# A change to a kernel

A Trainium2 kernel in raw Bass. Each change is traced through the code before it is run; then its result is given, and at the end why.

## The inputs

From the reference program:

~~~python
kernel_name = 'mk_gnn_resnorm_d4_gnn_r32_5cd20b'
~~~

The reference program's inputs, by name, type and shape:

~~~text
x: float32 [3125, 64]
src: int32 [103125]
dst: int32 [103125]
edge_attr_3: float32 [103125, 3]
edge_attr_32: float32 [103125, 32]
L0_gnn_W1: float32 [64, 64]
L0_gnn_a_src1: float32 [4, 16]
L0_gnn_a_dst1: float32 [4, 16]
L0_gnn_b1: float32 [64]
L0_gnn_W2: float32 [64, 64]
L0_gnn_a_src2: float32 [1, 64]
L0_gnn_a_dst2: float32 [1, 64]
L0_gnn_b2: float32 [64]
L1_gnn_q1_w: float32 [64, 64]
L1_gnn_q1_b: float32 [64]
L1_gnn_k1_w: float32 [64, 64]
L1_gnn_k1_b: float32 [64]
L1_gnn_v1_w: float32 [64, 64]
L1_gnn_v1_b: float32 [64]
L1_gnn_e1_w: float32 [32, 64]
L1_gnn_s1_w: float32 [64, 64]
L1_gnn_s1_b: float32 [64]
L1_gnn_q2_w: float32 [64, 64]
L1_gnn_q2_b: float32 [64]
L1_gnn_k2_w: float32 [64, 64]
L1_gnn_k2_b: float32 [64]
L1_gnn_v2_w: float32 [64, 64]
L1_gnn_v2_b: float32 [64]
L1_gnn_e2_w: float32 [32, 64]
L1_gnn_s2_w: float32 [64, 64]
L1_gnn_s2_b: float32 [64]
L1_gnn_skip_w: float32 [128, 64]
L1_gnn_skip_b: float32 [64]
L2_gnn_Wd1: float32 [3, 64]
L2_gnn_bd1: float32 [64]
L2_gnn_g1: float32 [64]
L2_gnn_b1: float32 [64]
L2_gnn_Wd2: float32 [64, 64]
L2_gnn_bd2: float32 [64]
L2_gnn_g2: float32 [64]
L2_gnn_b2: float32 [64]
L2_gnn_W1: float32 [64, 64]
L2_gnn_W2: float32 [64, 64]
L2_gnn_W3: float32 [64, 64]
~~~

## The kernel

This version passes the check below. Parts that the changes do not touch are left out, as marked.

~~~python
import numpy as np
import concourse.bass as bass
from concourse import mybir
from contextlib import ExitStack
N, E, D = 3125, 103125, 64
NP, NT = 125, 25
T = 128
J = 4
W = J * T
G = 102
U = 3
B = 6
assert B % U == 0 and G % B == 0
S = G * W
EP = 2 * S
TILES = EP // T
# ... lines 17 to 20 left out
MLP_IN = ["gat1", "gat2"]
KINDS = ["gat1", "gat2", "tc1", "tc2", "pt", "gc1", "gc2"]
CI, CB, CM, CN = 0, 128, 256, 320
# ... lines 24 to 36 left out
def build(nc, a):
    f32, bf16, i32 = mybir.dt.float32, mybir.dt.bfloat16, mybir.dt.int32
    ALU, ACT, AX = mybir.AluOpType, mybir.ActivationFunctionType, mybir.AxisListType.X
    ds = bass.ds
    on_axis0 = lambda ap: bass.IndirectOffsetOnAxis(ap=ap, axis=0)
    ctx = ExitStack()
    def sb(name, shape, dt=f32):
        return ctx.enter_context(nc.sbuf_tensor(name, shape, dt))
    def dram(name, shape, dt=f32):
        return nc.dram_tensor(name, shape, dt, kind="Internal").ap()
    sems = {}
    def sem(name):
        if name not in sems:
            sems[name] = ctx.enter_context(nc.semaphore(name))
        return sems[name]
    def need(eng, name, value):
        if not isinstance(value, int) or value > 0:
            eng.wait_ge(sem(name), value)
    with ctx:
# ... lines 56 to 58 left out
        flags = dram("flags", [G, 2, 2 * W], bf16)
        ends = dram("ends", [EP, 128])
        ends3 = dram("ends3", [EP, 64])
        dist = dram("dist", [G, 128, W])
        starts_d = dram("starts_d", [N + 1])
        cst = sb("cst", [128, CW])
        ident, bones = cst[:, CI:CI + 128], cst[:, CB:CB + 128]
# ... lines 66 to 68 left out
        X = sb("X", [NP, NT, D])
        H = sb("H", [NP, NT, D])
        scratch = [sb(f"scratch{i}", [128, NT, D]) for i in range(3)]
        tmp, SK = [t[0:NP] for t in scratch[0:2]], scratch[2][0:NP]
# ... lines 73 to 76 left out
        h1T = sb("h1T", [65, NT, NP])
# ... lines 78 to 82 left out
        idx_end = sb("idx_end", [NP, NT], i32)
        idx_a = sb("idx_a", [NP, NT], i32)
        idx_b = sb("idx_b", [NP, NT], i32)
        idx_t = sb("idx_t", [NP, NT], i32)
        midd = sb("midd", [64, 2], i32)
        cross = sb("cross", [64, 1])
        crossb = sb("crossb", [64, 1])
        wc = {"gat1": sb("wc_gat1", [65, 192]), "gat2": sb("wc_gat2", [65, 192]),
              "tc1": sb("wc_tc1", [65, 256]), "tc2": sb("wc_tc2", [65, 256]), "pt": sb("wc_pt", [65, 192])}
        wT = sb("wT", [64, 2, 64])
        avec = sb("avec", [64, 4])
        amat = sb("amat", [64, 2, 192])
        skw = sb("skw", [65, 2, 64])
        we = [sb(f"we{i}", [64, 128]) for i in range(2)]
# ... lines 97 to 103 stand in the diff
        ix = [sb(f"ix{i}", [128, 2 * J], i32) for i in range(U)]
        xd = [sb(f"xd{i}", [128, J, 2, 64]) for i in range(U)]
        fl = [sb(f"fl{i}", [128, 2 * W], bf16) for i in range(U)]
        ea = [sb(f"ea{i}", [128, W]) for i in range(U)]
        ex = [sb(f"ex{i}", [128, W]) for i in range(U)]
        sr = sb("sr", [128, W])
        sl = sb("sl", [128, W])
        M = [sb(f"M{i}", [128, W + 1]) for i in range(U)]
        arg = sb("arg", [128, 2 * W])
        ap = sb("ap", [128, 2 * W])
        pv = sb("pv", [128, W])
        num = [sb(f"num{i}", [128, W]) for i in range(U)]
        den = [sb(f"den{i}", [128, W]) for i in range(U)]
        O = [sb(f"O{i}", [128, 2, J, 128]) for i in range(U)]
# ... lines 118 to 121 left out
        parity = sb("parity", [64, 2])
        ps = [ctx.enter_context(nc.psum_tensor(f"ps{i}", [128, 512], f32)) for i in range(8)]
        pX, pS, pV, pR, pN, pD = ps[0], ps[1], ps[2:5], ps[5], ps[6], ps[7]
        flat = lambda t: t.rearrange("p t c -> p (t c)")
        bc = lambda t: t.unsqueeze(2).to_broadcast([NP, NT, 64])
        class Chain:
            def __init__(self, name):
                self.eng, self.sem, self.n = None, sem(name), 0
            def __call__(self, instruction):
                self.n += 1
                instruction.then_inc(self.sem, 1)
                self.eng.wait_ge(self.sem, self.n)
        node_chain = Chain("vector_chain")
        def dve_chain(dve):
# ... lines 136 to 250 stand in the diff
            return KINDS.index(kind)
        def base(kind):
            return G * (int(kind[-1]) - 1) if kind.startswith("gc") else G * order(kind)
        def count(kind, it, c):
# ... lines 255 to 260 stand in the diff
            return 2 if kind.startswith("gc") else 4 if kind.startswith("gat") else 5
        def loads_before(kind):
# ... lines 263 to 273 stand in the diff
        def pass_sp(sp, kind):
            gc = kind.startswith("gc")
            if not gc:
                sp.wait_ge(sem(f"{kind}_spread"), 16 * 2 * NT)
            def step(it, c, first, last):
                s = c % U
                g = B * it + c
                n = count(kind, it, c)
                if kind in MLP_IN and c % 2 == 0:
                    mlp_load(sp, kind, it, c)
                need(sp, f"{kind}_gathered{s}", 2 * J * 16 * lap(it, c))
                sp.dma_start(ix[s][:, :], a["src_g"][ds(g, 1), :, :].rearrange("a p j -> p (a j)")) \
                    .then_inc(sem(f"indices{s}"), 16)
                loaded = sem(f"loaded{s}")
                if gc:
                    need(sp, "gc_summed", n - U)
                    for h in range(2):
                        sp.dma_start(fl[s][64 * h:64 * h + 64, 0:W],
                                     flags[ds(g, 1), h, 0:W].to_broadcast([64, W])).then_inc(loaded, 16)
                    return
                need(sp, "shifted", n - U)
                need(sp, "values_turned", n - U)
                for h in range(2):
                    sp.dma_start(fl[s][64 * h:64 * h + 64, :], flags[ds(g, 1), h, :].to_broadcast([64, 2 * W])) \
                        .then_inc(loaded, 16)
                sv = spread.rearrange("(c g j p) f -> c g p j f", c=2, g=G, j=J)
                for h in range(2):
                    sp.dma_start(xd[s][:, :, h, :], sv[h, ds(g, 1)].rearrange("a p j f -> p (a j) f")) \
                        .then_inc(loaded, 16)
                if kind in ("tc1", "tc2"):
                    sp.dma_start(ea[s][0:64, :], a["ea32"][ds(g, 1), :, :].rearrange("a p j -> p (a j)")) \
                        .then_inc(loaded, 16)
# ... lines 306 to 312 stand in the diff
            def step(it, c, first, last):
                s = c % U
                pool.wait_ge(sem(f"indices{s}"), 16 * (uses(kind, it, c) + 1))
                need(pool, "gc_turned" if gc else "values_turned", count(kind, it, c) - U)
                if not isinstance(it, int):
                    pool.nop(nofuse=True)
                for h in range(2):
                    for j in range(J):
                        k = h * J + j
                        src = table3 if gc else table
                        to = Gt[s][:, j, 0, 64 * h:64 * h + 64] if gc else Gt[s][:, j, h, :]
# ... lines 324 to 330 stand in the diff
            ek = 128 if kind == "pt" else 64
            VS = 2 if gat else U
            def turn(out, s, half, signal):
                if edge is not None:
                    pe.matmul(out[:, :], edge[0:ek, :], ea[s][0:ek, :], start=True, stop=False)
                for j in range(J):
                    rows = Gt[s][:, j, :, :].rearrange("p c f -> p (c f)")[:, half:256:2]
                    cols = out[:, T * j:T * j + T]
                    if edge is None:
                        last = pe.transpose(cols, rows, ident)
                    else:
                        last = pe.matmul(cols, rows, ident, start=False, stop=(j == J - 1))
                last.then_inc(sem(signal), 1)
            def turn_targets(it, c):
# ... lines 345 to 347 left out
                need(pe, "spread_out", n - 1)
                for j in range(J):
                    last = pe.transpose(pX[:, T * j:T * j + T],
                                        xd[s][:, j, :, :].rearrange("p c f -> p (c f)"), ident)
                last.then_inc(sem("targets_turned"), 1)
            def turn_sources(it, c):
                s = c % U
                n = count(kind, it, c)
                pe.wait_ge(sem(f"{kind}_gathered{s}"), 2 * J * 16 * (lap(it, c) + 1))
                need(pe, "combined", n - 1)
                turn(pS, s, 0, "logits_turned")
                need(pe, "weighed", n - VS)
                turn(pV[c % VS], s, 1, "values_turned")
            def score(it, c):
# ... lines 362 to 364 left out
                need(pe, "arguments", n - 1)
                pe.matmul(pR[:, :], bones8[:, :], sr[:, :], start=True, stop=True).then_inc(sem("scored"), 1)
            def turn_back(it, c):
# ... lines 368 to 370 left out
                need(pe, "evacuated", n - 1)
                for j in range(J):
                    out, part = pD[:, T * j:T * j + T], den[s][:, T * j:T * j + T]
                    if gat:
                        pe.matmul(out, part, even, start=True, stop=False)
                        pe.matmul(out, M[s][:, T * j + 1:T * j + T + 1], odd, start=False, stop=True)
                    else:
                        pe.transpose(out, part, ident)
                pe.wait_ge(sem("numerated"), n)
                for j in range(J):
                    last = pe.transpose(pN[:, T * j:T * j + T], num[s][:, T * j:T * j + T], ident)
                last.then_inc(sem("turned_back"), 1)
            def step(it, c, first, last):
                s = c % U
                if not last:
# ... lines 386 to 402 stand in the diff
        def sum_pe(pe, kind):
            def turn_back(it, c):
                s = c % U
                n = count(kind, it, c)
                pe.wait_ge(sem("gc_summed"), n)
                need(pe, "gc_evacuated", n - 1)
                for j in range(J):
                    last = pe.transpose(pN[:, T * j:T * j + T], num[s][:, T * j:T * j + T], ident)
                last.then_inc(sem("gc_back"), 1)
            def step(it, c, first, last):
                s = c % U
                n = count(kind, it, c)
                pe.wait_ge(sem(f"{kind}_gathered{s}"), 2 * J * 16 * (lap(it, c) + 1))
                need(pe, "gc_summed", n - U)
                for j in range(J):
                    turned = pe.transpose(pV[s][:, T * j:T * j + T], Gt[s][:, j, 0, :], ident)
                turned.then_inc(sem("gc_turned"), 1)
                if not first:
                    turn_back(it, c - 1)
            walk(pe, step)
            turn_back(0, G - 1)
        def merge_states(dve, kind, gc):
            chain = dve_chain(dve)
            if gc:
                dve.wait_ge(sem("gc_summed"), base(kind) + G)
                chain(dve.tensor_copy(mg[:, 1:2], num[U - 1][:, W - 1:W]))
            else:
                dve.wait_ge(sem("numerated"), base(kind) + G)
                dve.wait_ge(sem("denominated"), base(kind) + G)
# ... lines 432 to 434 left out
            dve.sem_inc(sem("last"), 1)
            dve.wait_ge(sem("moved"), 16 * (order(kind) + 1))
# ... lines 437 to 439 left out
            else:
# ... lines 441 to 445 left out
                dve.wait_ge(sem("merge_exp"), order(kind) + 1)
# ... lines 447 to 452 left out
                if kind.startswith("gat"):
# ... lines 454 to 457 left out
        def sum_dve(dve, kind):
            def step(it, c, first, last):
# ... lines 460 to 463 left out
                need(dve, "gc_back", n - U)
                need(dve, "gc_summed", n - 1)
                dve.tensor_tensor_scan(num[s][:, :], fl[s][:, 0:W], pV[s][:, :], num[s - 1][:, W - 1:W],
                                       ALU.mult, ALU.add).then_inc(sem("gc_summed"), 1)
            walk(dve, step)
            merge_states(dve, kind, True)
        def pass_dve(dve, kind):
            tc, gat = kind in ("tc1", "tc2"), kind.startswith("gat")
            tc_base = base(kind) - base("tc1")
            logit = pR if tc else sl if gat else sr
# ... lines 474 to 480 left out
            def step(it, c, first, last):
# ... lines 482 to 488 left out
                if not last:
                    spread_targets(it, c + 1)
                if gat:
# ... lines 492 to 494 left out
                if not first:
                    weigh(it, c - 1)
                if gat:
                    need(dve, "turned_back", n - U)
                dve.tensor_copy(M[s][:, 0:1], M[s - 1][:, W:W + 1]).then_inc(sem("max_carried"), 1)
                if tc:
                    dve.wait_ge(sem("scored"), n - base("tc1"))
                elif gat:
                    dve.wait_ge(sem("logits"), n)
                else:
                    dve.wait_ge(sem("combined"), n)
                dve.tensor_tensor_scan(M[s][:, 1:W + 1], new, logit[:, :], M[s - 1][:, W:W + 1],
                                       ALU.add, ALU.max).then_inc(sem("maxima"), 1)
                if not first:
                    sum_denominators(it, c - 1)
                dve.wait_ge(sem("max_carried"), n)
                dve.wait_ge(sem("maxima"), n)
                need(dve, "exponentiated", n - 1)
# ... lines 513 to 525 stand in the diff
                dve.wait_ge(sem("exponentiated"), n)
                dve.wait_ge(sem("values_turned"), n)
                need(dve, "numerated", n - 1)
                values = pV[c % (2 if gat else U)]
                dve.tensor_tensor(pv[:, :], ap[:, W:2 * W], values[:, :], ALU.mult) \
                    .then_inc(sem("weighed"), 1)
            def sum_denominators(it, c):
                s = c % U
                n = count(kind, it, c)
                need(dve, "turned_back", n - U)
                need(dve, "denominated", n - 1)
                dve.tensor_tensor_scan(den[s][:, :], ap[:, 0:W], ap[:, W:2 * W], den[s - 1][:, W - 1:W],
                                       ALU.mult, ALU.add).then_inc(sem("denominated"), 1)
            def sum_numerators(it, c):
                s = c % U
                dve.wait_ge(sem("weighed"), count(kind, it, c))
                dve.tensor_tensor_scan(num[s][:, :], ap[:, 0:W], pv[:, :], num[s - 1][:, W - 1:W],
                                       ALU.mult, ALU.add).then_inc(sem("numerated"), 1)
            spread_targets(0, 0)
            walk(dve, step)
            for part in (weigh, sum_denominators, sum_numerators):
                part(0, G - 1)
            merge_states(dve, kind, False)
            if gat:
                mlp_tail_dve(dve, kind)
        def pass_act(act, kind):
            gc, gat = kind.startswith("gc"), kind.startswith("gat")
            w = 64 if gc else 128
            to = (ends3 if gc else ends).rearrange("(c g j p) f -> c g p j f", c=2, g=G, j=J)
            def exponentiate(it, c):
                s = c % U
                n = count(kind, it, c)
                act.wait_ge(sem("arguments"), n)
                act.wait_ge(sem("decays"), n)
                need(act, "denominated", n - 1)
                need(act, "numerated", n - 1)
                act.activation(ap[:, :], arg[:, :], ACT.Exp).then_inc(sem("exponentiated"), 1)
            def evacuate(it, c):
                s = c % U
                n = count(kind, it, c)
                act.wait_ge(sem("gc_back" if gc else "turned_back"), n)
                need(act, f"stored{s}", 32 * uses(kind, it, c))
                o = sem("gc_evacuated" if gc else "evacuated")
                for k, bank in enumerate([pN] if gc else [pN, pD]):
                    kept = act.activation(O[s][:, :, :, 64 * k:64 * k + 64],
                                          bank[:, :].rearrange("p (j c f) -> p c j f", j=J, c=2), ACT.Copy)
                kept.then_inc(o, 1)
                act.wait_ge(o, n)
                for h in range(2):
                    act.dma_start(to[h, ds(B * it + c, 1)].rearrange("a p j f -> p (a j) f"), O[s][:, h, :, 0:w]) \
                        .then_inc(sem(f"stored{s}"), 16)
            def step(it, c, first, last):
                s = c % U
                if gc:
# ... lines 580 to 592 stand in the diff
                act.activation(mw[:, 2:4], mw[:, 2:4], ACT.Exp).then_inc(sem("merge_exp"), 1)
            if gat:
                mlp_tail_act(act, kind)
        def merge_sp(sp, kind):
            gc = kind.startswith("gc")
            sp.wait_ge(sem("last"), order(kind) + 1)
            sp.dma_start(mgb[:, :], mg[64:128, :]).then_inc(sem("moved"), 16)
            sp.wait_ge(sem("merged"), order(kind) + 1)
            for s in range(U):
                sp.wait_ge(sem(f"stored{s}"), 32 * (G // U) * (order(kind) + 1))
            if gc:
                sp.dma_start(ends3[S - 1, :].rearrange("(f a) -> f a", a=1), mw[:, 4:5]) \
                    .then_inc(sem("row_merged"), 16)
            else:
# ... lines 607 to 617 left out
        def scatter_pool(pool, kind):
            pool.wait_ge(sem("tabled"), NT * (order(kind) + 1))
# ... lines 620 to 625 left out
        def tables_sp(sp, kind):
            sp.wait_ge(sem("tabled"), NT * (order(kind) + 1))
# ... lines 628 to 632 left out
        def turns_before(kind, tag):
            done = [(k, g) for k in SOFT for g in (("x", "h2") if k == "tc2" else ("x",))]
            return len(CH) * done.index((kind, tag))
        def turn_nodes_pe(pe, kind, x, tag):
            b = turns_before(kind, tag)
            for k, (t0, m) in enumerate(CH):
                if k >= 2:
                    pe.wait_ge(sem("nodes_kept"), b + k - 1)
                for i in range(m):
                    last = pe.transpose(ps[7 * (k % 2)][0:64, NP * i:NP * i + NP], x[:, t0 + i, :], ident[0:NP, 0:NP])
                last.then_inc(sem("nodes_turned"), 1)
# ... lines 644 to 650 left out
        def tables_pe(pe, kind, x, to):
# ... lines 652 to 655 left out
            for t in range(NT):
                if t >= 2:
                    pe.wait_ge(sem("tabled"), NT * order(kind) + t - 1)
                pe.matmul(ps[5 + t % 2][0:NP, 0:w.shape[1]], to[:, t, :], w[:, :], start=True, stop=True) \
                    .then_inc(sem("multiplied"), 1)
        def tables_dve(dve, kind):
            w = wc[kind].shape[1]
            for t in range(NT):
                dve.wait_ge(sem("multiplied"), NT * order(kind) + t + 1)
# ... lines 665 to 668 left out
        def layer_norm(c, dve, kind, x):
            c(dve.tensor_reduce(st1[0][:, :], x[:, :, :], AX, ALU.add))
            c(dve.tensor_scalar(st1[0][:, :], st1[0][:, :], -1.0 / D, None, ALU.mult))
# ... lines 672 to 674 left out
            c(dve.tensor_scalar(st1[0][:, :], st1[0][:, :], 1.0 / D, EPS, ALU.mult, ALU.add))
            dve.sem_inc(sem("variances"), 1)
            dve.wait_ge(sem("deviations"), NORMS.index(kind) + 1)
            c(dve.reciprocal(st1[1][:, :], st1[1][:, :]))
            c(dve.tensor_tensor(x[:, :, :], x[:, :, :], bc(st1[1][:, :]), ALU.mult))
        def sqrt_act(act, kind, tag):
            if tag == "std":
                act.wait_ge(sem("variances"), NORMS.index(kind) + 1)
# ... lines 683 to 686 left out
        def divide(c, dve, kind, out):
            dve.wait_ge(sem("taken"), 16 * NT * (order(kind) + 1))
# ... lines 689 to 691 left out
        def add_self_loops(c, dve, kind):
# ... lines 693 to 697 left out
            dve.wait_ge(sem("taken"), 16 * NT * (order(kind) + 1))
# ... lines 699 to 701 left out
            for k in range(2):
                c(dve.tensor_tensor(pairs(SK[:, :, :])[:, :, :, k], packed[:, :, :, 1],
                                    has[:, :].unsqueeze(2).to_broadcast([NP, NT, 32]), ALU.mult))
# ... lines 705 to 710 left out
            dve.wait_ge(sem("loop_exps"), 2 * (order(kind) + 1))
# ... lines 712 to 721 left out
        def post_dve(dve, kind):
            c = dve_chain(dve)
            nxt = KINDS[KINDS.index(kind) + 1] if kind != "gc2" else "out"
            if kind == "gat1":
                add_self_loops(c, dve, kind)
                c(dve.tensor_tensor(H[:, :, :], H[:, :, :],
                                    bias[:, 0:1, :].to_broadcast([NP, NT, 64]), ALU.add))
# ... lines 729 to 734 left out
            elif kind == "gat2":
                add_self_loops(c, dve, kind)
                c(dve.tensor_tensor(H[:, :, :], H[:, :, :],
                                    bias[:, 1:2, :].to_broadcast([NP, NT, 64]), ALU.add))
# ... lines 739 to 764 left out
            else:
                dve.wait_ge(sem("taken"), 16 * NT * (order(kind) + 1))
# ... lines 767 to 777 left out
        def post_act(act, kind):
            if kind.startswith("gat"):
                act.wait_ge(sem("loop_args"), order(kind) + 1)
                for t in (tmp[0], SK):
                    act.activation(t[:, :, :], t[:, :, :], ACT.Exp).then_inc(sem("loop_exps"), 1)
            if kind == "gat1":
                act.wait_ge(sem("elu_arg"), 1)
                act.activation(tmp[1][:, :, :], tmp[0][:, :, :], ACT.Exp).then_inc(sem("elu_exp"), 1)
# ... lines 786 to 791 left out
        def post_pe(pe, kind):
# ... lines 793 to 797 left out
            for t in range(NT):
# ... lines 799 to 801 left out
                pe.matmul(out, h1T[0:64, t, :], skw[0:64, 0, :], start=True, stop=False)
                pe.matmul(out, xT[:, t, :], skw[:, 1, :], start=False, stop=True).then_inc(sem("skipped"), 1)
        node_in = {"gat1": (X, xT), "gat2": (H, xT), "tc1": (X, xT), "tc2": (H, h1T), "pt": (X, xT)}
        DI = TT[:, :, :].rearrange("p t c -> p (t c)").bitcast(i32)
        cur, prv = DI[0:G, 0:2 * W], DI[0:G, 2 * W:4 * W]
# ... lines 807 to 811 left out
        fbuf = O[0][0:G, :, :, :].rearrange("p c j f -> p (c j f)").bitcast(bf16)
        def setup_sp(sp):
# ... lines 814 to 823 left out
            load(heads_i, a["heads"].unsqueeze(0).to_broadcast([NP, TILES]))
            load(midd[:, :], a["mid"].unsqueeze(0).to_broadcast([64, 2]))
# ... lines 826 to 829 left out
            row = lambda v: v.rearrange("(a f) -> a f", a=1)
            for k, v in enumerate(["L0_gnn_a_src1", "L0_gnn_a_dst1", "L0_gnn_a_src2", "L0_gnn_a_dst2"]):
                load(avec[:, k:k + 1], col(a[v].rearrange("h c -> (h c)")))
            for k in (1, 2):
                w = wc[f"tc{k}"]
                for i, q in enumerate("kvqs"):
                    load(w[0:64, 64 * i:64 * i + 64], a[f"L1_gnn_{q}{k}_w"][:, :])
                    load(w[64:65, 64 * i:64 * i + 64], row(a[f"L1_gnn_{q}{k}_b"]))
                for c in range(2):
                    load(we[k - 1][DE * c:DE * c + DE, 64 * c:64 * c + 64], a[f"L1_gnn_e{k}_w"][:, :])
                load(bias[:, k - 1, :], a[f"L0_gnn_b{k}"].unsqueeze(0).to_broadcast([NP, 64]))
            load(skw[0:64, 0, :], a["L1_gnn_skip_w"][0:64, :])
            load(skw[0:64, 1, :], a["L1_gnn_skip_w"][64:128, :])
            load(skw[64:65, 1, :], row(a["L1_gnn_skip_b"]))
            for i, q in enumerate(["W2", "W3", "W1"]):
                load(wc["pt"][0:64, 64 * i:64 * i + 64], a[f"L2_gnn_{q}"][:, :])
            for c in range(2):
                load(wd1[3 * c:3 * c + 3, 64 * c:64 * c + 64], a["L2_gnn_Wd1"][:, :])
                load(wd1[6:7, 64 * c:64 * c + 64], row(a["L2_gnn_bd1"]))
                load(wd2[64 * c:64 * c + 64, 64 * c:64 * c + 64], a["L2_gnn_Wd2"][:, :])
                for i, q in enumerate(["g1", "b1", None, "g2", "b2"]):
                    if q:
                        load(pv4[64 * c:64 * c + 64, i:i + 1], col(a[f"L2_gnn_{q}"]))
                load(bd2row[:, 64 * c:64 * c + 64], row(a["L2_gnn_bd2"]))
            assert n[0] == 16 * LOADS, n[0] // 16
# ... lines 855 to 862 left out
            sp.dma_start(starts_d[N:N + 1].unsqueeze(0), ecol[:, :]).then_inc(sem("starts_out"), 16)
# ... lines 864 to 870 left out
        def setup_pool(pool):
            pool.wait_ge(sem("tile_index"), 1)
            for t in range(NT):
                pool.indirect_dma_start(out=rows_i[:, t, :], out_offset=None, in_=a["dst_rows"][:, :],
                                        in_offset=on_axis0(idx_t[:, t:t + 1])).then_inc(sem("rows_in"), 16)
        def setup_pe(pe):
            pe.wait_ge(sem("amat_made"), 1)
            for k in range(2):
                pe.matmul(ps[6][0:64, 192 * k:192 * k + 192], wT[:, k, :], amat[:, k, :], start=True, stop=True) \
                    .then_inc(sem("gat_weights"), 1)
            pe.matmul(ps[7][:, 0:1], bd2row[:, :], cst[0:1, CI:CI + 1], start=True, stop=True) \
                .then_inc(sem("bd2_turned"), 1)
        def setup_dve(dve):
# ... lines 884 to 891 stand in the diff
                dve.memset(w[64:65, :], 0.0)
            dve.memset(ecol[:, :], float(E))
            for s in (ex[U - 1], num[U - 1], den[U - 1], M[U - 1]):
                dve.memset(s[:, :], 0.0)
            dve.memset(mg[:, :], 0.0)
            dve.memset(epsc[:, :], EPS)
# ... lines 898 to 903 stand in the diff
                    block = amat[:, k, 128 * i:128 * i + 64]
                    mask = bones[0:64, 0:64] if k else hmask
                    c(dve.tensor_scalar(block, mask, avec[:, 2 * k + i:2 * k + i + 1], None, ALU.mult))
            c(dve.tensor_reduce(parity[:, 0:1], even[0:64, :], AX, ALU.add))
            c(dve.tensor_reduce(parity[:, 1:2], odd[0:64, :], AX, ALU.add))
            c(dve.tensor_scalar(bones8[:, :], bones, float(D) ** -0.5, None, ALU.mult))
            for t, p in ((wd1, 7), (wd2, 128), (bd2row, 1)):
                v = t[:, :].rearrange("p (c f) -> p c f", c=2)
                c(dve.tensor_reduce(mcol[0:p, :], v, AX, ALU.add))
                c(dve.tensor_scalar(mcol[0:p, :], mcol[0:p, :], -1.0 / D, None, ALU.mult))
                c(dve.tensor_tensor(v, v, mcol[0:p, :].unsqueeze(2).to_broadcast([p, 2, 64]), ALU.add))
            c(dve.tensor_scalar(wc["pt"][0:64, 0:64], wc["pt"][0:64, 0:64], -1.0, None, ALU.mult))
            dve.sem_inc(sem("amat_made"), 1)
            for k in range(2):
                dve.wait_ge(sem("gat_weights"), 2)
                c(dve.tensor_copy(wc[f"gat{k + 1}"][0:64, :], ps[6][0:64, 192 * k:192 * k + 192]))
            dve.wait_ge(sem("bd2_turned"), 1)
            c(dve.tensor_copy(pv4[:, 2:3], ps[7][:, 0:1]))
# ... lines 922 to 937 left out
            c(dve.tensor_tensor(R[:, :, :], R[:, :, :], nid.unsqueeze(2).to_broadcast([NP, NT, 128]), ALU.is_lt))
            c(dve.tensor_reduce(starts[:, :], R[:, :, :], AX, ALU.add))
            c(dve.scalar_tensor_tensor(starts[:, :], st1[0][:, :], float(T), starts[:, :], ALU.mult, ALU.add))
# ... lines 941 to 959 left out
            def place(out, value, keep):
# ... lines 961 to 967 left out
            place(idx_a, t1[:, :], t2[:, :])
            c(dve.tensor_scalar(t1[:, :], endsn[:, :], -1.0, float(3 * S), ALU.mult, ALU.add))
            c(dve.tensor_scalar(t2[:, :], endsn[:, :], float(S), None, ALU.is_gt))
            place(idx_b, t1[:, :], t2[:, :])
# ... lines 972 to 977 left out
        def _(sp):
            setup_sp(sp)
            for kind in KINDS:
# ... lines 981 to 986 left out
                if kind == "pt":
                    for q in range(U):
                        sp.wait_ge(sem(f"mlp_stored{q}"), 16 * (G // U))
# ... lines 990 to 995 left out
        def _(pool):
# ... lines 997 to 1005 left out
        def _(pe):
# ... lines 1007 to 1013 left out
        def _(dve):
# ... lines 1015 to 1021 left out
        def _(act):
# ... lines 1023 to 1028 left out
WEIGHTS = (["L0_gnn_" + w for w in ("a_src1", "a_dst1", "b1", "a_src2", "a_dst2", "b2")]
           + [f"L1_gnn_{w}{k}_{p}" for k in (1, 2) for w in "qkvs" for p in "wb"]
           + ["L1_gnn_e1_w", "L1_gnn_e2_w", "L1_gnn_skip_w", "L1_gnn_skip_b"]
           + ["L2_gnn_" + w for w in ("Wd1", "bd1", "g1", "b1", "Wd2", "bd2", "g2", "b2", "W1", "W2", "W3")])
def lay_out(inputs):
    f = {k: np.asarray(v) for k, v in inputs.items()}
    def streams(v, pad):
        v = np.concatenate([v, np.full((EP - E,) + v.shape[1:], pad, v.dtype)])
        return np.stack([v[:S], v[S:][::-1]])
    src = streams(f["src"], 0).reshape(2, G, J, T)
    dst = np.concatenate([f["dst"], np.full(EP - E, N, f["dst"].dtype)])
    both = streams(f["dst"], N)
    arrays = {
        "x": f["x"],
        "consts": shape_constants(),
        "src_g": np.ascontiguousarray(src.transpose(1, 3, 0, 2).reshape(G, T, 2 * J)),
        "dst_s": np.ascontiguousarray(np.concatenate([np.full((2, 1), -1, both.dtype), both], 1)),
        "dst_rows": dst.reshape(TILES, T),
        "heads": np.ascontiguousarray(dst[::T]),
        "mid": np.ascontiguousarray(dst[S - 1:S + 1]),
        "w1t": np.ascontiguousarray(f["L0_gnn_W1"].T),
        "w2t": np.ascontiguousarray(f["L0_gnn_W2"].T),
    }
    for name, key, k in (("ea32", "edge_attr_32", DE), ("ea3", "edge_attr_3", 3)):
        v = streams(f[key], 0).reshape(2, G, W, k)
        arrays[name] = np.ascontiguousarray(v.transpose(1, 0, 3, 2).reshape(G, 2 * k, W))
# ... lines 1055 to 1057 left out
def kernel(**inputs):
# ... lines 1059 to 1066 left out
    a["out"] = nc.dram_tensor("out_0", (N, D), mybir.dt.float32, kind="ExternalOutput").ap()
# ... lines 1068 to 1070 left out
~~~

## The check

Each version is built for the chip and then run in the instruction-level simulator with its race detector on. The run must end, and the outputs must be finite and agree with the reference within bounds. A version can fail by a data race, a semaphore race, a deadlock, NaN or inf, wrong values, a read of memory that it has not written, or a refusal by the build. The simulator fills memory that was never written with NaN and refuses most reads of bytes that still belong to an earlier tile. The race detector takes semaphore waits and drains, with what follows from them, as order. Queue order serves between TensorE's matmuls and transposes, except in the row-tile case below; on another engine it does not order a compute instruction's write after an earlier compute instruction's read, whatever the distance. It also counts as data races, when nothing orders them, two engines on one PSUM bank and 32-partition quadrant, reads included; two matmuls from different row tiles of one tiling mode into one bank and quadrant; and two Pool instructions in which different Q7 cores both read or both write the same 16 partitions, the cores being counted from each operand's start partition. A wait on an engine's compute instruction covers its earlier compute instructions. Most reads of SBUF or PSUM bytes last written under another tensor's name are refused, padding included.

## Change 1, to the kernel above

~~~diff
--- before.py
+++ after.py
@@ -97,7 +97,7 @@
         bias = sb("bias", [NP, 2, 64])
         wd1 = sb("wd1", [7, 128])
         wd2 = sb("wd2", [128, 128])
-        pv4 = sb("pv4", [128, 5])
+        pv4 = sb("pv4", [128, 6])
         mcol = sb("mcol", [128, 2])
         epsc = sb("epsc", [128, 1])
         Gt = [sb(f"Gt{i}", [128, J, 2, 128]) for i in range(U)]
@@ -136,115 +136,184 @@
             node_chain.eng = dve
             return node_chain
         MG = G // 2
-        LAG = 5
-        TAIL = [MG - 2, MG - 1]
-        assert G % 4 == 2 and MG % U == 0
-        mu, mvar = pR, pV[2]
-        ring = [scratch[i][:, :, :].rearrange("p t c -> p (t c)")[:, W * j:W * j + W]
-                for i in range(2) for j in range(3)]
-        msq, root = [scratch[2][:, :, :].rearrange("p t c -> p (t c)")[:, W * j:W * j + W] for j in range(2)]
-        mx = ea
-        def mlp_layer(it, c):
-            k, b = c % 2, (c - LAG * (c % 2)) // 2
-            loop = not isinstance(it, int)
-            return (k, it, b) if c >= 0 and (b >= 0 or loop) else None
-        def mlp_count(kind, it, b):
-            return MG * order(kind) + B // 2 * it + b + 1
+        LAG = 7
+        K = 2 * J
+        BATCHES = G // U + 1
+        LATE = [m for m in range(G, 2 * (MG - 1) + LAG + 1) if m % 2]
+        assert MG % U == 0 and len(LATE) == U and LAG >= 2 * U + 1
+        mu = mspread = pR
+        mv = pV[2][:, 0:2 * U * K]
+        rootT = pV[2][0:U * K, 128:256]
+        parts = lambda t: [t[:, :, :].rearrange("p t c -> p (t c)")[:, W * j:W * j + W] for j in range(3)]
+        ring = parts(scratch[0]) + parts(scratch[1])
+        first = parts(scratch[2])
+        second = [t[:, :] for t in ea]
+        early = h1T[0:64, :, :].rearrange("p t c -> p (t c)")
+        mx = [early[0:7, W * j:W * j + W] for j in range(U)]
+        picks = early[0:U * K, U * W:U * W + 64 * U * K]
+        msq = sb("msq", [128, W])
+        root = sb("root", [128, U * K])
+        roots = sb("roots", [U * K, 128])
+        def mlp_here(it, m):
+            return not isinstance(it, int) or m in LATE or (0 <= m < G and not (m % 2 and m < LAG))
+        def mlp_before(kind, it, m):
+            m = m // 2 if m < LAG else G - U + LATE.index(m) if m in LATE else m - U
+            return G * order(kind) + B * it + m
+        def mlp_done(kind, it, m):
+            return mlp_before(kind, it, m) + 1
+        def mlp_group(it, m):
+            return (m - LAG * (m % 2)) // 2
         def mlp_lap(kind, it, b):
             return MG // U * order(kind) + it + b // U
-        def mlp_slot(k, b):
-            return (2 * b + LAG * k) % (2 * U)
-        def all_before(eng, name, kind, k, it, b):
-            other = b - (LAG + 1) // 2 if k == 0 else b + LAG // 2
-            if other >= MG:
-                other = MG - 1
-            need(eng, f"{name}{k}", mlp_count(kind, it, b - 1))
-            need(eng, f"{name}{1 - k}", mlp_count(kind, it, other))
+        def batch_before(kind, it, i):
+            return BATCHES * order(kind) + B // U * it + i
+        def batch_layers(it, i):
+            return LATE if i == BATCHES - 1 else [m for m in range(U * i, U * i + U) if mlp_here(it, m)]
+        def batch_columns(m):
+            i, place = (BATCHES - 1, LATE.index(m)) if m in LATE else (m // U, m % U)
+            return i, K * (U * (i % 2) + place), K * place
         def mlp_load(sp, kind, it, c):
             b = c // 2
             q = b % U
-            need(sp, "mlp_product0", mlp_count(kind, it, b - U))
+            if b >= U or order(kind) > 0:
+                sp.wait_ge(sem("mlp_products"), mlp_done(kind, it, c - 2 * U))
             g = MG * order(kind) + B // 2 * it + b
-            sp.dma_start(mx[q][0:6, 0:W], a["ea3"][ds(g, 1), :, :].rearrange("a p j -> p (a j)")) \
+            sp.dma_start(mx[q][0:6, :], a["ea3"][ds(g, 1), :, :].rearrange("a p j -> p (a j)")) \
                 .then_inc(sem(f"mlp_in{q}"), 16)
-        def mlp_product(pe, kind, k, it, b):
-            q, n = b % U, mlp_count(kind, it, b)
-            if k == 0:
-                pe.wait_ge(sem(f"mlp_in{q}"), 16 * (mlp_lap(kind, it, b) + 1))
+        def mlp_product(pe, kind, it, m):
+            b = mlp_group(it, m)
+            if m % 2:
+                pe.wait_ge(sem("mlp_gelus"), mlp_done(kind, it, m - LAG))
+                w, x = wd2[:, :], first[b % U]
             else:
-                pe.wait_ge(sem("mlp_gelu0"), n)
-            all_before(pe, "mlp_scaled", kind, k, it, b)
-            w, x = (wd2[:, :], ring[mlp_slot(0, b)]) if k else (wd1[:, :], mx[q][0:7, 0:W])
-            pe.matmul(mu[:, :], w, x, start=True, stop=True).then_inc(sem(f"mlp_product{k}"), 1)
-        def mlp_variance(pe, kind, k, it, b):
-            pe.wait_ge(sem(f"mlp_squared{k}"), mlp_count(kind, it, b))
-            all_before(pe, "mlp_logged", kind, k, it, b)
-            pe.matmul(mvar[:, :], bones, msq, start=True, stop=True).then_inc(sem(f"mlp_variance{k}"), 1)
-        def mlp_root(act, kind, k, it, b):
-            n = mlp_count(kind, it, b)
-            act.wait_ge(sem(f"mlp_product{k}"), n)
-            all_before(act, "mlp_variance", kind, k, it, b)
-            if k:
-                act.activation(msq, mu[:, :], ACT.Square, bias=pv4[:, 2:3]).then_inc(sem("mlp_squared1"), 1)
-            else:
-                act.activation(msq, mu[:, :], ACT.Square).then_inc(sem("mlp_squared0"), 1)
-            act.wait_ge(sem(f"mlp_variance{k}"), n)
-            all_before(act, "mlp_scaled", kind, k, it, b)
-            act.activation(root, mvar[:, :], ACT.Ln, bias=epsc[:, :], scale=1.0 / D) \
-                .then_inc(sem(f"mlp_logged{k}"), 1)
-            act.wait_ge(sem(f"mlp_logged{k}"), n)
-            act.activation(root, root, ACT.Exp, scale=-0.5).then_inc(sem(f"mlp_rooted{k}"), 1)
-        def mlp_scale(dve, kind, k, it, b):
-            dve.wait_ge(sem(f"mlp_rooted{k}"), mlp_count(kind, it, b))
-            out = ring[mlp_slot(k, b)]
-            if k:
-                need(dve, f"mlp_stored{b % U}", 16 * mlp_lap(kind, it, b))
-                dve.scalar_tensor_tensor(out, mu[:, :], pv4[:, 2:3], root, ALU.add, ALU.mult) \
-                    .then_inc(sem("mlp_scaled1"), 1)
-            else:
-                need(dve, "mlp_product1", mlp_count(kind, it, b - U))
-                dve.tensor_tensor(out, mu[:, :], root, ALU.mult).then_inc(sem("mlp_scaled0"), 1)
-        def mlp_gelu(act, kind, k, it, b):
-            n = mlp_count(kind, it, b)
-            act.wait_ge(sem(f"mlp_scaled{k}"), n)
-            y = ring[mlp_slot(k, b)]
-            act.activation(y, y, ACT.Gelu, scale=pv4[:, 3 * k:3 * k + 1],
-                           bias=pv4[:, 1 + 3 * k:2 + 3 * k]).then_inc(sem(f"mlp_gelu{k}"), 1)
-        def mlp_store(act, kind, it, b):
-            act.wait_ge(sem("mlp_gelu1"), mlp_count(kind, it, b))
-            g = MG * order(kind) + B // 2 * it + b
-            act.dma_start(dist[ds(g, 1), :, :].rearrange("a p j -> p (a j)"), ring[mlp_slot(1, b)]) \
-                .then_inc(sem(f"mlp_stored{b % U}"), 16)
-        def mlp_gelus(act, kind, it, c):
-            layers = [mlp_layer(it, c - i) for i in range(U, 0, -1)]
-            for layer in layers:
-                if layer:
-                    mlp_gelu(act, kind, *layer)
-            for layer in layers:
-                if layer and layer[0]:
-                    mlp_store(act, kind, *layer[1:])
+                pe.wait_ge(sem(f"mlp_in{b % U}"), 16 * (mlp_lap(kind, it, b) + 1))
+                w, x = wd1[:, :], mx[b % U]
+            need(pe, "mlp_kept", mlp_before(kind, it, m))
+            pe.matmul(mu[:, :], w, x, start=True, stop=True).then_inc(sem("mlp_products"), 1)
+        def mlp_keep(act, kind, it, m):
+            act.wait_ge(sem("mlp_products"), mlp_done(kind, it, m))
+            u = ring[m % (2 * U)]
+            act.activation(u, mu[:, :], ACT.Identity, bias=pv4[:, 2 if m % 2 else 5:3 if m % 2 else 6]) \
+                .then_inc(sem("mlp_kept"), 1)
+            act.wait_ge(sem("mlp_kept"), mlp_done(kind, it, m))
+            need(act, "mlp_variances", mlp_before(kind, it, m))
+            act.activation(msq[:, :], u, ACT.Square).then_inc(sem("mlp_squared"), 1)
+        def mlp_variance(pe, kind, it, m):
+            i, column, _ = batch_columns(m)
+            pe.wait_ge(sem("mlp_squared"), mlp_done(kind, it, m))
+            need(pe, "mlp_logged", batch_before(kind, it, i - 1))
+            for j in range(J):
+                last = pe.matmul(mv[:, column + 2 * j:column + 2 * j + 2], msq[:, T * j:T * j + T],
+                                 bones[:, 0:128:64], start=True, stop=True)
+            last.then_inc(sem("mlp_variances"), 1)
+        def batch_roots(act, kind, it, i):
+            n = batch_before(kind, it, i)
+            act.wait_ge(sem("mlp_variances"), mlp_done(kind, it, batch_layers(it, i)[-1]))
+            need(act, "mlp_roots_turned", n)
+            act.activation(root[:, :], mv[:, K * U * (i % 2):K * U * (i % 2) + K * U], ACT.Ln,
+                           bias=epsc[:, :], scale=1.0 / D).then_inc(sem("mlp_logged"), 1)
+            act.wait_ge(sem("mlp_logged"), n + 1)
+            act.activation(root[:, :], root[:, :], ACT.Exp, scale=-0.5).then_inc(sem("mlp_rooted"), 1)
+        def batch_turn(pe, kind, it, i):
+            n = batch_before(kind, it, i)
+            pe.wait_ge(sem("mlp_rooted"), n + 1)
+            need(pe, "mlp_roots_kept", n)
+            pe.transpose(rootT, root[:, :], ident).then_inc(sem("mlp_roots_turned"), 1)
+        def batch_keep(dve, kind, it, i):
+            dve.wait_ge(sem("mlp_roots_turned"), batch_before(kind, it, i) + 1)
+            need(dve, "mlp_spread", mlp_before(kind, it, batch_layers(it, i)[0]))
+            dve.tensor_copy(roots[:, :], rootT).then_inc(sem("mlp_roots_kept"), 1)
+        def mlp_spread(pe, kind, it, m, product):
+            i, _, row = batch_columns(m)
+            pe.wait_ge(sem("mlp_roots_kept"), batch_before(kind, it, i) + 1)
+            pe.wait_ge(sem("mlp_kept"), mlp_done(kind, it, product))
+            need(pe, "mlp_scaled", mlp_before(kind, it, m))
+            for j in range(J):
+                r = row + 2 * j
+                last = pe.matmul(mspread[:, T * j:T * j + T], picks[:, 64 * r:64 * r + 128], roots[:, :],
+                                 start=True, stop=True)
+            last.then_inc(sem("mlp_spread"), 1)
+        def mlp_scale(dve, kind, it, m):
+            u = ring[m % (2 * U)]
+            dve.wait_ge(sem("mlp_spread"), mlp_done(kind, it, m))
+            dve.tensor_tensor(u, u, mspread[:, :], ALU.mult).then_inc(sem("mlp_scaled"), 1)
+        def mlp_gelus(act, kind, it, i):
+            layers = batch_layers(it, i)
+            for m in layers:
+                b, k = mlp_group(it, m), m % 2
+                act.wait_ge(sem("mlp_scaled"), mlp_done(kind, it, m))
+                if k and (b >= U or order(kind) > 0):
+                    act.wait_ge(sem(f"mlp_stored{b % U}"), 16 * mlp_lap(kind, it, b))
+                act.activation((second if k else first)[b % U], ring[m % (2 * U)], ACT.Gelu,
+                               scale=pv4[:, 3 * k:3 * k + 1], bias=pv4[:, 1 + 3 * k:2 + 3 * k]) \
+                    .then_inc(sem("mlp_gelus"), 1)
+            for m in layers:
+                if m % 2:
+                    b = mlp_group(it, m)
+                    act.wait_ge(sem("mlp_gelus"), mlp_done(kind, it, m))
+                    act.dma_start(dist[ds(MG * order(kind) + B // 2 * it + b, 1), :, :]
+                                  .rearrange("a p j -> p (a j)"), second[b % U]) \
+                        .then_inc(sem(f"mlp_stored{b % U}"), 16)
+        def mlp_due(it, m):
+            m = m - U - 1
+            return m if mlp_here(it, m) else None
+        def mlp_step_pe(pe, kind, it, c, place):
+            if place == 0 and c > 0 and mlp_here(it, c - 1):
+                mlp_variance(pe, kind, it, c - 1)
+            if place == 2 and c % U == 1 and c > U:
+                batch_turn(pe, kind, it, c // U - 1)
+            if place == (2 if c % U == 1 else 1) and mlp_due(it, c) is not None:
+                mlp_spread(pe, kind, it, mlp_due(it, c), last_layer(it, c - 1))
+            if place == 2 and mlp_here(it, c):
+                if mlp_due(it, c) is not None:
+                    pe.wait_ge(sem("mlp_scaled"), mlp_done(kind, it, mlp_due(it, c)))
+                mlp_product(pe, kind, it, c)
+        def last_layer(it, m):
+            while not mlp_here(it, m):
+                m -= 1
+            return m
+        def mlp_step_act(act, kind, it, c):
+            if c % U == 0 and c > U:
+                mlp_gelus(act, kind, it, c // U - 2)
+            if c % U == 0 and c > 0:
+                batch_roots(act, kind, it, c // U - 1)
+            if mlp_here(it, c):
+                mlp_keep(act, kind, it, c)
+        def mlp_step_dve(dve, kind, it, c, place):
+            if c % U == 1 and c > U and place == 1:
+                batch_keep(dve, kind, it, c // U - 1)
+            if place == (c % U == 1) and mlp_due(it, c) is not None:
+                mlp_scale(dve, kind, it, mlp_due(it, c))
         def mlp_tail_pe(pe, kind):
-            mlp_variance(pe, kind, *mlp_layer(0, G - 1))
-            for b in TAIL:
-                mlp_product(pe, kind, 1, 0, b)
-                mlp_variance(pe, kind, 1, 0, b)
+            full = G // U - 1
+            mlp_variance(pe, kind, 0, G - 1)
+            mlp_spread(pe, kind, 0, G - U - 1, G - 1)
+            batch_turn(pe, kind, 0, full)
+            for m in batch_layers(0, full):
+                mlp_spread(pe, kind, 0, m, G - 1)
+            pe.wait_ge(sem("mlp_scaled"), mlp_done(kind, 0, G - 1))
+            for m in LATE:
+                mlp_product(pe, kind, 0, m)
+                mlp_variance(pe, kind, 0, m)
+            batch_turn(pe, kind, 0, full + 1)
+            for m in LATE:
+                mlp_spread(pe, kind, 0, m, LATE[-1])
         def mlp_tail_act(act, kind):
-            left = [mlp_layer(0, c) for c in range(G - 1 - (G - 2) % U, G)]
-            for layer in left:
-                mlp_gelu(act, kind, *layer)
-            for layer in left:
-                if layer[0]:
-                    mlp_store(act, kind, *layer[1:])
-            for b in TAIL:
-                mlp_root(act, kind, 1, 0, b)
-            for b in TAIL:
-                mlp_gelu(act, kind, 1, 0, b)
-            for b in TAIL:
-                mlp_store(act, kind, 0, b)
+            full = G // U - 1
+            batch_roots(act, kind, 0, full)
+            mlp_gelus(act, kind, 0, full - 1)
+            mlp_gelus(act, kind, 0, full)
+            for m in LATE:
+                mlp_keep(act, kind, 0, m)
+            batch_roots(act, kind, 0, full + 1)
+            mlp_gelus(act, kind, 0, full + 1)
         def mlp_tail_dve(dve, kind):
-            mlp_scale(dve, kind, *mlp_layer(0, G - 1))
-            for b in TAIL:
-                mlp_scale(dve, kind, 1, 0, b)
+            full = G // U - 1
+            mlp_scale(dve, kind, 0, G - U - 1)
+            for i in (full, full + 1):
+                batch_keep(dve, kind, 0, i)
+                for m in batch_layers(0, i):
+                    mlp_scale(dve, kind, 0, m)
             for q in range(U):
                 dve.wait_ge(sem(f"mlp_stored{q}"), 16 * (MG // U) * (order(kind) + 1))
         def order(kind):
@@ -255,6 +324,8 @@
             return base(kind) + B * it + c + 1
         def lap(it, c):
             return B // U * it + c // U
+        def head(kind):
+            return 2 * B if kind in MLP_IN else B
         def rows_merged(kind):
             return sum(1 if k.startswith("gc") else 2 for k in KINDS[:order(kind) + 1])
         def nload(kind):
@@ -263,11 +334,11 @@
             return 16 * (G // U) * sum(nload(k) for k in KINDS[:order(kind)])
         def uses(kind, it, c):
             return (G // U) * order(kind) + lap(it, c)
-        def walk(eng, step):
-            for c in range(B):
+        def walk(eng, step, head=B):
+            for c in range(head):
                 step(0, c, c == 0, False)
-            with eng.Fori(0, G // B - 2) as it:
-                for c in range(B, 2 * B):
+            with eng.Fori(0, (G - B - head) // B) as it:
+                for c in range(head, head + B):
                     step(it, c, False, False)
             for c in range(G - B, G):
                 step(0, c, False, c == G - 1)
@@ -306,7 +377,7 @@
                 if kind == "pt":
                     sp.dma_start(ea[s][:, :], dist[ds(g, 1), :, :].rearrange("a p j -> p (a j)")) \
                         .then_inc(loaded, 16)
-            walk(sp, step)
+            walk(sp, step, head(kind))
         def pass_pool(pool, kind):
             gc = kind.startswith("gc")
             pool.wait_ge(sem("tables_written"), 16 * (order(kind) + 1))
@@ -324,7 +395,7 @@
                         pool.indirect_dma_start(out=to, out_offset=None, in_=src[:, :],
                                                 in_offset=on_axis0(ix[s][:, k:k + 1])) \
                             .then_inc(sem(f"{kind}_gathered{s}"), 16)
-            walk(pool, step)
+            walk(pool, step, head(kind))
         def pass_pe(pe, kind):
             gat = kind.startswith("gat")
             edge = None if gat else ident if kind == "pt" else we[int(kind == "tc2")]
@@ -386,17 +457,18 @@
                     turn_targets(it, c + 1)
                 if kind in ("tc1", "tc2"):
                     score(it, c)
-                if gat and mlp_layer(it, c - 1):
-                    mlp_variance(pe, kind, *mlp_layer(it, c - 1))
+                if gat:
+                    mlp_step_pe(pe, kind, it, c, 0)
+                    mlp_step_pe(pe, kind, it, c, 1)
                 if not last:
                     turn_sources(it, c + 1)
                 if not first:
                     turn_back(it, c - 1)
-                if gat and mlp_layer(it, c):
-                    mlp_product(pe, kind, *mlp_layer(it, c))
+                if gat:
+                    mlp_step_pe(pe, kind, it, c, 2)
             turn_targets(0, 0)
             turn_sources(0, 0)
-            walk(pe, step)
+            walk(pe, step, head(kind))
             turn_back(0, G - 1)
             if gat:
                 mlp_tail_pe(pe, kind)
@@ -513,13 +585,15 @@
                 dve.tensor_tensor(arg[:, W:2 * W], logit[:, :], M[s][:, 1:W + 1], ALU.subtract) \
                     .then_inc(sem("arguments"), 1)
                 dve.tensor_tensor(arg[:, 0:W], M[s][:, 0:W], new, ALU.add).then_inc(sem("shifted"), 1)
+                if gat:
+                    mlp_step_dve(dve, kind, it, c, 0)
                 if not first:
                     sum_numerators(it, c - 1)
                 dve.wait_ge(sem("shifted"), n)
                 dve.tensor_tensor(arg[:, 0:W], arg[:, 0:W], M[s][:, 1:W + 1], ALU.subtract) \
                     .then_inc(sem("decays"), 1)
-                if gat and mlp_layer(it, c - 1):
-                    mlp_scale(dve, kind, *mlp_layer(it, c - 1))
+                if gat:
+                    mlp_step_dve(dve, kind, it, c, 1)
             def weigh(it, c):
                 s = c % U
                 n = count(kind, it, c)
@@ -580,13 +654,11 @@
                     evacuate(it, c)
                     return
                 exponentiate(it, c)
-                if gat and c % U == 1:
-                    mlp_gelus(act, kind, it, c)
                 if not first:
                     evacuate(it, c - 1)
-                if gat and mlp_layer(it, c):
-                    mlp_root(act, kind, *mlp_layer(it, c))
-            walk(act, step)
+                if gat:
+                    mlp_step_act(act, kind, it, c)
+            walk(act, step, head(kind))
             if not gc:
                 evacuate(0, G - 1)
                 act.wait_ge(sem("merge_arg"), order(kind) + 1)
@@ -884,8 +956,10 @@
             c = dve_chain(dve)
             for t in (xT, h1T):
                 dve.memset(t[64:65, :, :], 1.0)
-            for t in mx:
-                dve.memset(t[0:32, 0:W], 1.0)
+            for x in mx:
+                dve.memset(x, 1.0)
+            dve.memset(pV[2][:, :], 0.0)
+            dve.memset(pv4[:, 5:6], 0.0)
             for t in (we[0], we[1], wd1, wd2):
                 dve.memset(t[:, :], 0.0)
             for w in (wc["gat1"], wc["gat2"], wc["pt"]):
@@ -898,6 +972,8 @@
             c(dve.memset(arg[:, :], 0.0))
             dve.sem_inc(sem("cleared"), 1)
             dve.wait_ge(sem("setup_loaded"), 16 * LOADS)
+            c(dve.tensor_copy(picks.rearrange("p (r f) -> p r f", f=64),
+                              ident[0:U * K, 0:U * K].unsqueeze(2).to_broadcast([U * K, U * K, 64])))
             for k in range(2):
                 c(dve.tensor_copy(amat[:, k, 64:128], ident[0:64, 0:64]))
                 for i in range(2):
~~~

### Trace

1. The diff in order.
 - `pv4` widens from 5 to 6 columns.
 - The MLP block is rewritten. Layers m run one per step, with LAG 7. Roots go in batches of U=3 layers. `mu` and `mspread` share pR; `mv` (columns 0:48) and `rootT` (partitions 0:24, columns 128:256) share pV[2]. `mx` and `picks` lie in h1T, and `msq`, `root` and `roots` are new.
 - New semaphores are `mlp_products`, `mlp_kept`, `mlp_squared`, `mlp_variances`, `mlp_logged`, `mlp_rooted`, `mlp_roots_turned`, `mlp_roots_kept`, `mlp_spread`, `mlp_scaled` and `mlp_gelus`.
 - `head` makes the gat prologue 12 steps, and `walk` takes it in SP, Pool, PE, DVE (if its unprinted or unchanged call agrees) and ACT.
 - PE, DVE and ACT steps call `mlp_step_*`.
 - Setup memsets `mx`, pV[2] and `pv4[:, 5:6]`, and fills `picks`.

2. Loop counts. Head 12, then (102-6-12)/6 = 14 trips of 6, reaching 96, then 96 to 101. DVE keeps `walk(dve, step)`: 6 peeled steps, then (102-12)/6 = 15 trips with `it` from 0 and c from 6. Does this DVE numbering agree? At c=6, it=0 in that loop, `mlp_here` returns True because `it` is not an integer, so odd layers below 7 would count as present. Step 3 follows this.

3. The default is `head=B` and DVE's call appears as context in the printed kernel, in no hunk: `spread_targets(0, 0)`, `walk(dve, step)`. DVE's loop covers c=6..11 with register `it`. At c=7, `mlp_step_dve` with place 1: `batch_keep(dve, kind, it, 2-1=1)`. Then `mlp_due(it, 7)` takes m=3, and `mlp_here(it, 3)` is True for a register, so `mlp_scale(dve, kind, it, 3)` runs. PE at c=7 has it=0 as an integer: `mlp_here(0, 3)` is `0 <= 3 < 102 and not (odd and 3 < 7)`, False. PE issues no spread of layer 3.

4. What does DVE then wait for? `mlp_before(kind, it, 3)` is 102*order + 6*it + 3//2 = 1 at it=0, so `mlp_done` = 2. `mlp_spread` has reached 2 after layers 0 and 2, so the wait passes at once. DVE multiplies ring[3] by pR in place and increments `mlp_scaled` to 3, one too many. At c=9, m=5 likewise: `mlp_done` = 5//2+1 = 3, another surplus increment. The loop's own m=3 and m=5 also recur each trip, now standing for layers 6*it+3 and 6*it+5; with count 6*it + m//2 + 1 for m<7 against the true 6*it + m - 3 + 1. For m=3 that is 2 against 1, for m=5 it is 3 against 3, for m=4 3 against 2.

5. What else differs at it=0? pR at that moment: PE at step 7 places no spread, and `mlp_product(7)` writes pR when `mlp_gelus` and `mlp_kept` allow. DVE's scale of layer 3 reads pR after `batch_keep(1)`, with only `mlp_spread` >= 2. PE's product of layer 7 waits for neither `mlp_scaled` of 3 nor anything later on DVE, because `mlp_due(0, 7)` is None for PE. So a DVE read and a PE write of pR, one bank and all quadrants, have nothing between them. ring[3] itself has no earlier `mlp_keep` on ACT, since layer 3 is absent there. Ring slot 3 belongs to scratch[1], whose earlier contents are not printed.

6. Is the mismatch only a matter of DVE's walk? Suppose DVE's step numbering matched PE's head of 12; does the PSUM order hold then? pV[2] carries `mv` and `rootT`. At c=7 PE runs `batch_turn` of batch 1 and writes `rootT`; DVE copies it with `dve.tensor_copy(roots[:, :], rootT)` at the end of its step 7, after `decays` of 7. For most batches PE next runs `mlp_spread`, which waits `mlp_roots_kept`. At c=7 the due layer 3 is absent on PE, so that wait is missing.

7. What does PE do next on pV[2]? `mlp_variance(7)` at step 8 place 0, writing `mv` columns of the same bank, partitions 0 to 127. Its waits: `mlp_squared` for 7 and `mlp_logged`. ACT's square of layer 7 follows `product(7)` and `exponentiate(7)`, which reach DVE only up to `decays(7)`, in front of the copy. `turn_targets(9)` asks `spread_out` of 8, issued at the top of DVE's step 7, also earlier. `turn_back(6)` reaches `numerated(6)`, also earlier. The first PE wait on `mlp_roots_kept` for batch 1 is `mlp_spread(4)` at step 8 place 1, behind the variance. Quadrant 0 of pV[2] is thus read by DVE and written by PE unordered. The Trainium skill's PSUM page says such accesses must be guarded by bank and quadrant, whatever the columns. This holds under either numbering of DVE.

8. Other batches: at c=4 the due layer is 0 and the wait is there; at c=10 it is 6, present. Variance against ACT's `Ln` is closed: the square of layer 3i follows `batch_roots(i-1)` on ACT, and the wait on `mlp_squared` covers it.

9. Remaining places. `picks` ends at 1536+1536 = 3072 of 3125 columns, and the last slice 64*22+128 = 1536 fits. In gat1 the unused `mv` columns hold the setup zeros, so `Ln` sees only EPS there. Ring reuse on ACT, gelu read then `Identity` write at c=6, is closed by the wait on `mlp_logged` inside `batch_roots`. For gat2, `mlp_load` at c=0 asks 102-3+1 = 100 products, which gat1 reaches. `first` is rewritten only after ACT has waited for the product that read it.

10. Deadlock before that? `batch_turn(1)` waits `mlp_rooted` from ACT step 6; ACT's gelus of batch 0 wait `mlp_scaled` of layers 0 and 2 (done values 1 and 2), which DVE supplies from spreads 0 and 2. These waits are met by step 7, so the run reaches the pair in step 7.

11. Weighing. The unordered pair on pV[2] at steps 7 and 8 is fixed by the program's waits, whatever the timing. DVE's head, if left as printed, adds a second one on pR and surplus counts. Both appear early in gat1, ahead of any output comparison. The forecast is a data race on a PSUM bank.

Verdict before the run: it fails with a data race (chance of passing: 6 in 100).

### Result

The version read memory that it had not written, or went out of bounds.

~~~text
RuntimeError: Attempt to read data for sbuf tensor scratch1 (id: 11) accessed memory that's uninitialized
~~~

## Trying a fix

Steps 3 and 5 found it: the uninitialized `scratch1` read is DVE's surplus `mlp_scale` of layer 3 reading `ring[3]`. DVE's `walk` needs `head(kind)`. Step 7's separate pair on `pV[2]` needs a wait on `mlp_roots_kept` after `batch_turn`, because layer 3 has no spread to supply it.

~~~diff
--- before.py
+++ after.py
@@ -263,4 +263,5 @@
             if place == 2 and c % U == 1 and c > U:
                 batch_turn(pe, kind, it, c // U - 1)
+                pe.wait_ge(sem("mlp_roots_kept"), batch_before(kind, it, c // U - 1) + 1)
             if place == (2 if c % U == 1 else 1) and mlp_due(it, c) is not None:
                 mlp_spread(pe, kind, it, mlp_due(it, c), last_layer(it, c - 1))
@@ -617,5 +618,5 @@
                                        ALU.mult, ALU.add).then_inc(sem("numerated"), 1)
             spread_targets(0, 0)
-            walk(dve, step)
+            walk(dve, step, head(kind))
             for part in (weigh, sum_denominators, sum_numerators):
                 part(0, G - 1)
~~~

With twelve integer steps, DVE skips layers 3 and 5 as PE and ACT do, and its counts agree. The added wait puts the copy of `rootT` before `mlp_variance` of layer 7; elsewhere `mlp_spread` already waits for the same count, so no cycle of waits should arise. DVE's copy needs only work that PE issued earlier. The remaining risk is in the left-out lines and in the many new buffers shared with `h1T` and `ea`; a pass is more likely than not. Chance of passing: 82 in 100.

The patched version passed the check.

The run confirms that the two lines together pass; none was made on a chip. It does not test the `mlp_roots_kept` wait alone, so that hunk is not proven. The wait gives up one overlap: in step 7 `mlp_product` of layer 7 now stands behind DVE's copy of `rootT`. At the other batches `mlp_spread` asks for the same count next. The wait could also stand in front of `mlp_variance` of layer 7, the write that needs it.

## Why change 1 failed

The rule that decides is the check's own: memory never written holds NaN, and most reads of it are refused, DVE's read of `ring[3]` here among them. Before the change SP, Pool, PE, DVE and ACT walked with the same six peeled steps, so a layer present on one engine was present on all.

A chip would be harmed too. The stray scales of layers 3 and 5 each raise `mlp_scaled` once, so later PE waits can pass before DVE has finished reading pR. That follows from the code; not run.

The trace in hindsight. Step 5 held the fault and let it go. It noted that `ring[3]` "has no earlier `mlp_keep` on ACT", then stopped at contents "not printed". `tmp, SK = [t[0:NP] for t in scratch[0:2]], scratch[2][0:NP]` shows that writes through `tmp[1]` leave partitions 125 to 127 untouched, so a 128-partition read there needed a writer from the ring. In DVE's step 7 that read stands directly after the `rootT` copy, so step 10, which let the run go on to the pair of step 7, passed over it, and step 11 should have ranked it first.

The pair of steps 6 and 7, the `rootT` copy against `mlp_variance(7)`, follows from the waits that are printed (`turn_targets`, which PE runs between them, has left-out lines), but no message reports it, and no run had DVE's head mended without the wait. The patched version orders it: PE asks for `mlp_roots_kept` of 2 in step 7. The pR race of step 5 goes with DVE's head.

To carry over. When a change lengthens the peeled prologue of a loop that several engines walk in step, check every engine's `walk` call, and for each step that differs find who wrote the buffer it reads, over all its partitions.
